# A change to a kernel

A Trainium2 kernel in raw Bass. Each change is traced through the code before it is run; then its result is given, and at the end why.

## The inputs

The reference program's inputs, by name, type and shape:

~~~text
x: float32 [64, 64, 128]
ctx_512: float32 [64, 64, 64]
itok_BxS2xS_0_7: int32 [64, 64, 64]
L0_attn_W_in: float32 [128, 256]
L0_attn_conv_x_w: float32 [128, 1, 4]
L0_attn_conv_x_b: float32 [128]
L0_attn_conv_z_w: float32 [128, 1, 4]
L0_attn_conv_z_b: float32 [128]
L0_attn_W_q: float32 [128, 96]
L0_attn_W_k: float32 [128, 96]
L0_attn_W_v: float32 [128, 192]
L0_attn_W_g: float32 [128, 192]
L0_attn_W_gk: float32 [128, 4]
L0_attn_W_b: float32 [128, 4]
L0_attn_b_b: float32 [4]
L0_attn_A_log: float32 [4]
L0_attn_dt_bias: float32 [4]
L0_attn_g_norm_w: float32 [48]
L0_attn_W_so: float32 [192, 128]
L0_attn_W_out: float32 [256, 128]
L0_xattn_ln1_g: float32 [128]
L0_xattn_ln1_b: float32 [128]
L0_xattn_ln2_g: float32 [128]
L0_xattn_ln2_b: float32 [128]
L0_xattn_a1_wq: float32 [16, 128, 32]
L0_xattn_a1_wk: float32 [16, 128, 32]
L0_xattn_a1_wv: float32 [16, 128, 32]
L0_xattn_a1_li1_w: float32 [512, 128]
L0_xattn_a1_li1_b: float32 [128]
L0_xattn_a1_lnx_g: float32 [128]
L0_xattn_a1_lnx_b: float32 [128]
L0_xattn_a1_lny_g: float32 [128]
L0_xattn_a1_lny_b: float32 [128]
L0_xattn_a1_ln3_g: float32 [128]
L0_xattn_a1_ln3_b: float32 [128]
L0_xattn_a1_li2_w: float32 [128, 512]
L0_xattn_a1_li2_b: float32 [512]
L0_xattn_a1_li3_w: float32 [512, 128]
L0_xattn_a1_li3_b: float32 [128]
L0_xattn_a2_wq: float32 [16, 128, 32]
L0_xattn_a2_wk: float32 [16, 64, 32]
L0_xattn_a2_wv: float32 [16, 64, 32]
L0_xattn_a2_li1_w: float32 [512, 128]
L0_xattn_a2_li1_b: float32 [128]
L0_xattn_a2_lnx_g: float32 [128]
L0_xattn_a2_lnx_b: float32 [128]
L0_xattn_a2_lny_g: float32 [64]
L0_xattn_a2_lny_b: float32 [64]
L0_xattn_a2_ln3_g: float32 [128]
L0_xattn_a2_ln3_b: float32 [128]
L0_xattn_a2_li2_w: float32 [128, 512]
L0_xattn_a2_li2_b: float32 [512]
L0_xattn_a2_li3_w: float32 [512, 128]
L0_xattn_a2_li3_b: float32 [128]
L0_ffn_in_proj_w: float32 [384, 128]
L0_ffn_in_proj_b: float32 [384]
L0_ffn_out_w: float32 [128, 128]
L0_ffn_out_b: float32 [128]
L0_ffn_gate_w: float32 [8, 128]
L0_ffn_gate_b: float32 [8]
L0_ffn_w1: float32 [8, 512, 128]
L0_ffn_b1: float32 [8, 512]
L0_ffn_w2: float32 [8, 128, 512]
L0_ffn_b2: float32 [8, 128]
L0_ffn_ln1_g: float32 [128]
L0_ffn_ln1_b: float32 [128]
L0_ffn_ln2_g: float32 [128]
L0_ffn_ln2_b: float32 [128]
L1_attn_w_qkv: float32 [128, 384]
L1_attn_w_out: float32 [128, 128]
L1_attn_b_out: float32 [128]
L1_xattn_proj_in: float32 [8, 256, 128]
L1_xattn_proj_out: float32 [8, 128, 256]
L1_ffn_Wg: float32 [128, 8]
L1_ffn_W1: float32 [8, 128, 512]
L1_ffn_b1: float32 [8, 512]
L1_ffn_W2: float32 [8, 512, 128]
L1_ffn_b2: float32 [8, 128]
~~~

## The kernel

This version passes the check below. Parts that the changes do not touch are left out, as marked.

~~~python
from contextlib import ExitStack
import numpy as np
import concourse.bass as bass
from concourse import mybir
F32 = mybir.dt.float32
I32 = mybir.dt.int32
ALU = mybir.AluOpType
ACT = mybir.ActivationFunctionType
AX = mybir.AxisListType.X
EPS = 1e-5
NEG = -1e30
NT = 2
W = 128 * NT
NB = 2 * NT
NG = 32 // NT
NS = 4
NP = 8 // NS
def delay(a, b):
    return 60 if a == b else 260 if b == "pe" else 200 if a == "pe" else 140
TL = 1
class Op:
    def __init__(self, eng, fn, waits, sem, ns):
        self.eng, self.fn, self.waits, self.sem, self.ns = eng, fn, waits, sem, ns
        self.used = False
        self.n = None
        self.t = None
class Queues:
    ENG = ("pe", "act", "dve", "pool", "sp")
    def __init__(self):
        self.q = {e: [] for e in self.ENG}
        self.part = {}
        self.slot = -1
    def put(self, eng, fn, *waits, sem=None, ns=150, table=None):
        flat = []
        def add(w):
            if w is None:
                return
            if isinstance(w, Op):
                w.used = True
                flat.append(w)
            else:
                for x in w:
                    add(x)
        add(waits)
        op = Op(eng, fn, flat, sem, ns)
        op.table = table
        self.part.setdefault((eng, self.slot), []).append(op)
        return op
    def merge(self):
# ... lines 50 to 54 left out
        while left:
            best = None
            for k, ops in self.part.items():
                if at[k] == len(ops):
                    continue
                if k not in ready:
                    t = 0.0
                    for w in ops[at[k]].waits:
                        if w.t is None:
                            t = None
                            break
                        t = max(t, w.t + delay(w.eng, k[0]))
                    if t is None:
                        continue
                    ready[k] = t
                start = max(clock[k[0]], ready[k])
                if best is None or (start, ready[k]) < best[0]:
                    best = ((start, ready[k]), k)
            (start, _), k = best
# ... lines 74 to 76 left out
            left -= 1
            if op.table is not None and op.table != table:
                table = op.table
                start += 1283
# ... lines 81 to 83 left out
    def number(self):
        for e in self.ENG:
            n = 0
            for op in self.q[e]:
                if op.sem is None and op.used:
                    n += 1
                    op.n = n
    def emit(self, eng, handle, sems):
        seen = {}
        for op in self.q[eng]:
            need = {}
            for w in op.waits:
                key = w.eng if w.sem is None else w.sem
                val = w.n if w.sem is None else 16
                if need.get(key, 0) < val:
                    need[key] = val
            for key, val in need.items():
                if seen.get(key, 0) < val:
                    seen[key] = val
                    handle.wait_ge(sems[key], val)
            ins = op.fn(handle)
            if op.sem is not None:
                ins.then_inc(sems[op.sem], 16)
            elif op.used:
                ins.then_inc(sems[eng], 1)
def columns(parts):
    at, out = 0, {}
    for name, n in parts:
        out[name] = (at, n)
        at += n
    return out, at
CST, CST_N = columns([
    ("ident", 128), ("le", 128), ("sl", 128), ("nm0", 128), ("nm1", 128), ("nm2", 128), ("nm3", 128), ("nn", 128),
    ("laterT", 64), ("causal", 64), ("m32", 4), ("m8", 16), ("m24", 4), ("tri", 64), ("half", 1), ("one", 1), ("eids", 8),
])
COL, COL_N = columns([
    ("cxw", 4), ("cxb", 1), ("czw", 4), ("czb", 1),
    ("a1_xg", 1), ("a1_xb", 1), ("a1_yg", 1), ("a1_yb", 1), ("a1_3g", 1), ("a1_3b", 1), ("a1_li2b", 4),
    ("a2_xg", 1), ("a2_xb", 1), ("a2_yg", 1), ("a2_yb", 1), ("a2_3g", 1), ("a2_3b", 1), ("a2_li2b", 4),
    ("ipb", 2), ("f_b1", 32), ("g_b1", 32), ("f_b2", 128), ("g_b2", 128),
])
ROW, ROW_N = columns([
    ("ln1g", 128), ("ln1b", 128), ("a1_li1b", 128), ("a1_li3b", 128), ("ln2g", 128), ("ln2b", 128),
    ("a2_li1b", 128), ("a2_li3b", 128), ("vb", 128), ("outb", 128), ("f1g", 128), ("f1b", 128), ("f2g", 128), ("f2b", 128),
    ("bout", 128), ("gnw", 48), ("dtb", 8), ("alog", 4), ("gateb", 8),
])
WA, WA_N = columns([
    ("win", 256), ("wtm", 584), ("wso", 256), ("wout", 256),
    ("a1_wq", 512), ("a1_wk", 512), ("a1_wv", 512), ("a1_li1", 512), ("a1_li2", 512), ("a1_li3", 512),
    ("a2_wq", 512), ("a2_wk", 512), ("a2_wv", 512), ("a2_li1", 512), ("a2_li2", 512), ("a2_li3", 512),
])
WS, WS_N = columns([("ip", 384), ("fo", 128), ("fg", 8), ("qkv", 384), ("lo", 128), ("wg", 8)])
WM_N = 8192
WX_N = 4096
def build(nc, x, ctx, itok, cst, col, row, wa, ws, wf, wx, wl, out):
    Q = Queues()
    put = Q.put
    es = ExitStack()
    with es:
        def sb(name, cols, dt=F32):
            return es.enter_context(nc.sbuf_tensor(name, [128, cols], dt))
        X = sb("X", 32 * 128)
# ... lines 146 to 151 left out
        EA = sb("EA", 4)
        AR_N = 35200
        AR = sb("AR", AR_N)
        PS = es.enter_context(nc.psum_tensor("PS", [128, 8, 512], F32))
        names = list(Queues.ENG)
        dma_names = []
        def c(name, a=0, b=None):
            o, n = CST[name]
            return Cs[:, o + a:o + (n if b is None else b)]
        def cl(name, j=0):
            o, n = COL[name]
            return Cl[:, o + j:o + j + 1]
        def rw(name):
            o, n = ROW[name]
            return Rw[:, o:o + n]
        def w_a(name):
            o, n = WA[name]
            return R0[:, o:o + n]
        def w_s(name):
            o, n = WS[name]
            return Wsm[:, o:o + n]
        ID = c("ident")
        def dma(dst, src, *waits):
            name = f"d{len(dma_names)}"
            dma_names.append(name)
            return put("sp", lambda e: e.dma_start(dst, src), *waits, sem=name)
        def cost(eng, o):
            n = 1
            for d in o.shape[1:]:
                n *= d
            return {"act": 100 + 0.8 * n, "dve": 70 + 1.04 * n, "pool": 60 + 2.2 * n, "pools": 100 + 4.0 * n, "pow": 180 * n}[eng]
        def mm(o, l, r, start, stop, *w):
            return put("pe", lambda e: e.matmul(o, l, r, start=start, stop=stop), *w, ns=1.75 * max(int(np.prod(r.shape[1:])), 64))
        def tr(o, i, *w):
            n = i.shape[0]
            return put("pe", lambda e: e.transpose(o, i, ID[0:n, 0:n]), *w, ns=107)
        def act(o, i, f, *w, bias=0.0, scale=1.0):
            return put("act", lambda e: e.activation(o, i, f, bias=bias, scale=scale), *w, ns=cost("act", o) + (60 if not isinstance(scale, float) else 0),
                       table=f if f in (ACT.Exp, ACT.Silu, ACT.Gelu, ACT.Ln) else None)
        def tt(eng, o, a, b, op, *w):
            return put(eng, lambda e: e.tensor_tensor(o, a, b, op), *w, ns=cost("pow" if op == ALU.pow else eng, o))
        def ts(eng, o, a, s1, s2, op0, op1, *w):
            if op1 is None:
                return put(eng, lambda e: e.tensor_scalar(o, a, s1, None, op0), *w, ns=cost("pools" if eng == "pool" else eng, o))
            return put(eng, lambda e: e.tensor_scalar(o, a, s1, s2, op0, op1), *w, ns=cost("pools" if eng == "pool" else eng, o))
        def stt(o, a, s, b, op0, op1, *w):
            return put("dve", lambda e: e.scalar_tensor_tensor(out=o, in0=a, scalar=s, in1=b, op0=op0, op1=op1), *w, ns=cost("dve", o))
        def red(o, a, op, *w):
            return put("dve", lambda e: e.tensor_reduce(o, a, AX, op), *w, ns=cost("dve", a))
        def cp(eng, o, a, *w):
            if eng == "act":
                return act(o, a, ACT.Copy, *w)
            return put(eng, lambda e: e.tensor_copy(o, a), *w, ns=cost(eng, o))
        def bc(ap, dim, n):
            return ap.unsqueeze(dim).broadcast_to(list(ap.shape[:dim]) + [n] + list(ap.shape[dim:]))
        class Slot:
            def __init__(self, i):
                self.i = i
                self.turn = 0
                self.free = [[] for _ in range(NP)]
                self.end = []
                self.base, self.size = 0, 0
                self.at = 0
            def one(self):
                b = self.turn % NP
                self.turn += 1
                return b, PS[:, NP * self.i + b, :], self.free[b]
            def two(self):
                if self.turn % 2:
                    self.turn += 1
                b = self.turn % NP
                self.turn += 2
                p = NP * self.i + b
                return b, PS[:, p:p + 2, :].rearrange("p a n -> p (a n)"), self.free[b] + self.free[b + 1]
            def read(self, b, tok, n=1):
                for j in range(n):
                    self.free[b + j] = [tok] if isinstance(tok, Op) else list(tok)
            def reset(self):
                self.at = self.base
            def buf(self, n):
                a = self.at
                self.at += n
                assert self.at <= self.base + self.size, (self.at - self.base, self.size)
                return AR[:, a:a + n]
# ... lines 236 to 247 left out
        def stats(src, n, st, mv, rs, *w):
            last = []
            for t in range(n):
                a = put("dve", lambda e, t=t: e.bn_stats(st[:, t, :], src[:, t, :]), *w)
                last.append(a)
            ag = [put("dve", lambda e, t=t: e.bn_aggr(mv[:, t, :], st[:, t, :]), last[t]) for t in range(n)]
            a = ts("dve", rs, mv[:, :, 1], EPS, None, ALU.add, None, ag)
            half = c("half").broadcast_to([128, n])
            b = tt("pool", rs, rs, half, ALU.pow, a, t_cst)
            return ag[-1], b
        def norm(dst, src, n, mv, rs, *w, eng="dve"):
            return [ts(eng, dst[:, t, :], src[:, t, :], mv[:, t, 0:1], rs[:, t:t + 1], ALU.subtract, ALU.mult, *w)
                    for t in range(n)]
        def v3(ap, a):
            return ap.rearrange("p (a b) -> p a b", a=a)
        def flip(s, src, waits, outs):
# ... lines 264 to 266 left out
            for t in range(NT):
                last = tr(ps[0:n, 128 * t:128 * t + 128], src[:, t, :], fr, waits[t] if len(waits) == NT else waits, t_cst)
            done = []
            for eng, o, sc, bi, w in outs:
                if sc is None:
                    done.append(cp(eng, o, ps[0:n, :], last, w))
                elif eng == "act":
                    done.append(act(o, ps[0:n, :], ACT.Identity, last, w, t_col, done[-1:], bias=bi, scale=sc))
                else:
                    done.append(ts(eng, o, ps[0:n, :], sc, bi, ALU.mult, ALU.add, last, w, t_col, done[-1:]))
            s.read(b, done)
            return done
        class Small:
            def __init__(self, s):
                self.st = v3(s.buf(6 * NT), NT)
                self.mv = v3(s.buf(2 * NT), NT)
                self.rs = s.buf(NT)
        def quads(s, D, project, tail, qm, kF, V, v_done, B, oT, scale, mode):
            NA = 2 * NB
            qv = qm.rearrange("p (b j s) -> p b j s", b=NB, j=4)
            P, mx, sm, PT = B["P"], B["mx"], B["sm"], B["PT"]
            P3 = P.rearrange("p (a t) -> p a t", t=64)
            def scores(tok):
                b, S, fr = s.one()
                for i in range(NB):
                    for j in range(4):
                        p, h = j // 2, 64 * (j % 2)
                        last = mm(S[h:h + 64, p * W + i * 64:p * W + i * 64 + 64], qv[:, i, j, :],
                                  kF[:, 64 * i:64 * i + 64], True, True, fr, tok)
                B["qm_free"] = [last]
                return b, S, last
            nxt = scores(project(0))
            yield
            done = []
            for g in range(4):
                b, S, last = nxt
                S3 = S.rearrange("p (a t) -> p a t", t=64)
                if mode == "causal":
                    a = tt("dve", P3, S3, bc(c("causal"), 1, NA), ALU.add, last, B["P_free"])
                    s.read(b, a)
                    m = red(mx, P3, ALU.max, a, B["mx_free"])
                    a = tt("dve", P3, P3, bc(mx, 2, 64), ALU.subtract, m)
                else:
                    m = red(mx, S3, ALU.max, last, B["mx_free"])
                    a = tt("dve", P3, S3, bc(mx, 2, 64), ALU.subtract, m, B["P_free"])
                    s.read(b, a)
                B["mx_free"] = [a]
                e = act(P, P, ACT.Exp, a, scale=scale)
                yield
                if g < 3:
                    tok = project(g + 1)
                r = red(sm, P3, ALU.add, e, B["sm_free"])
                r = put("dve", lambda e_: e_.reciprocal(sm, sm), r, ns=119)
                yield
                b, T, fr = s.one()
                for i in range(NB):
                    last = tr(T[:, 128 * i:128 * i + 128], P[:, 128 * i:128 * i + 128], fr, e)
                B["P_free"] = [last, r]
                if mode == "later":
                    t0 = tt("dve", v3(PT, NA), v3(T, NA), bc(c("laterT"), 1, NA), ALU.mult, last, B["PT_free"])
                else:
                    t0 = cp("act", PT, T, last, B["PT_free"])
                s.read(b, t0)
                yield
                b, O, fr = s.one()
                for p in range(2):
                    for i in range(NT):
                        col0 = (i * 2 + p) * 4 * D
                        last = mm(O[:, col0:col0 + 4 * D], PT[:, p * W + i * 128:p * W + i * 128 + 128],
                                  V[:, i, :, (4 * g + 2 * p) * D:(4 * g + 2 * p + 2) * D], True, True, fr, t0, v_done)
                B["PT_free"] = [last]
                if g < 3:
                    nxt = scores(tok)
                h0 = 0 if D == 32 else 4 * g
                part = []
                for be in range(2):
                    for pi in range(2):
                        i0 = O[64 * pi:64 * pi + 64, 0:8 * NT * D].rearrange(
                            "p (i a e h d) -> p i a e h d", i=NT, a=2, e=2, h=2)[:, :, :, be, pi, :]
                        o0 = oT[64 * be:64 * be + 64, :, :].rearrange(
                            "p i (h d) -> p i h d", d=D)[:, :, h0 + pi:h0 + pi + 3:2, :]
                        r0 = sm[64 * pi:64 * pi + 64, :].rearrange("p (a i e) -> p i a e", a=2, i=NT)[:, :, :, be]
                        part.append(tt("dve", o0, i0, bc(r0, 3, D), ALU.mult, last, r, B["oT_free"]))
                s.read(b, part)
                B["sm_free"] = part
                B["o_done"] = part
                done += part
                if tail is not None:
                    tail(g)
                yield
            B["o_done"] = done
        def zero_half(V, *w):
            return [put("dve", lambda h, e=e: h.memset(V[64 * e:64 * e + 64, :, 1 - e, :], 0.0), *w, ns=500) for e in range(2)]
        def attn_bufs(s):
            return {"P": s.buf(2 * W), "mx": s.buf(2 * NB), "sm": s.buf(2 * NB), "PT": s.buf(2 * W),
                    "P_free": [], "mx_free": [], "sm_free": [], "PT_free": [], "qm_free": [], "oT_free": []}
        def mha(s, pf, xin, xin_done, xb, B, U, mode, ystuff):
            sm = U["small"]
            zx, zy = U["zx"], U["zy"]
            ag, rs = stats(xin, NT, sm.st, sm.mv, sm.rs, xin_done)
            yield
            nz = norm(U["z"], xin, NT, sm.mv, sm.rs, ag, rs)
            t_xb = tt("pool", xb, xin, bc(rw(pf + "_li1b"), 1, NT), ALU.add, xin_done, t_row, U["xb_free"])
            yield
            outs = [("act", zx, cl(pf + "_xg"), cl(pf + "_xb"), U["z_free"])]
            if ystuff is None:
                outs.append(("dve", zy, cl(pf + "_yg"), cl(pf + "_yb"), U["z_free"]))
            d = flip(s, U["z"], nz, outs)
            t_zx = d[0]
            if ystuff is None:
                t_zy = d[1]
                KY = 128
            else:
                yT, t_y = ystuff
                t_zy = flip(s, yT, t_y, [("act", zy[0:64, :], cl(pf + "_yg")[0:64], cl(pf + "_yb")[0:64], U["z_free"])])[0]
                KY = 64
            yield
            V = U["V"]
            v_done = []
            for t in range(NT):
                b, ps, fr = s.one()
                m = mm(ps, zy[0:KY, 128 * t:128 * t + 128], w_a(pf + "_wv")[0:KY, :], True, True, fr, t_zy, t_wa1)
                eng = "act" if t % 2 else "dve"
                part = [cp(eng, V[64 * e:64 * e + 64, t, e, :], ps[64 * e:64 * e + 64, :], m) for e in range(2)]
                v_done += part
                s.read(b, part)
            yield
            oF_done = []
            oT = U["oT"]
            def project(g):
                b, ps, fr = s.one()
                ps = ps[:, 0:W]
                m = mm(ps, w_a(pf + "_wq")[:, 128 * g:128 * g + 128], zx, True, True, fr, t_zx, t_wa1)
                qv = U["qm"].rearrange("p (b j s) -> p b j s", b=NB, j=4)
                q_done = []
                for j in range(4):
                    i0 = ps.rearrange("p (b s) -> p b s", b=NB)
                    if g % 2:
                        q_done.append(act(qv[:, :, j, :], i0, ACT.Copy, m, B["qm_free"], scale=c("m32", j, j + 1)))
                    else:
                        q_done.append(ts("dve", qv[:, :, j, :], i0, c("m32", j, j + 1), None, ALU.mult, None, m, B["qm_free"]))
                s.read(b, q_done)
                b, ps, fr = s.one()
                ps = ps[:, 0:W]
                m = mm(ps, w_a(pf + "_wk")[0:KY, 128 * g:128 * g + 128], zy[0:KY, :], True, True, fr, t_zy)
                k_done = cp("act", U["kF"], ps, m, B["qm_free"])
                s.read(b, k_done)
                return q_done, k_done
            def tail(g):
                b, ps, fr = s.one()
                for t in range(NT):
                    m = tr(ps[:, 128 * t:128 * t + 128], oT[:, t, :], fr, B["o_done"])
                B["oT_free"] = [m]
                oF_done.append(cp("act", U["oF"][:, W * g:W * g + W], ps[:, 0:W], m))
                s.read(b, oF_done[-1])
            yield from quads(s, 32, project, tail, U["qm"], U["kF"], V, [v_done, U["vz"]], B, oT, 32 ** -0.5, mode)
            b, ps, fr = s.one()
            for t in range(NT):
                for g in range(4):
                    m = mm(ps[:, 128 * t:128 * t + 128], U["oF"][:, W * g + 128 * t:W * g + 128 * t + 128],
                           w_a(pf + "_li1")[:, 128 * g:128 * g + 128], g == 0, g == 3, fr, oF_done)
            yield
# ... lines 429 to 438 left out
            yield
            h = U["oF"]
            h_done = []
            for f in range(4):
# ... lines 443 to 455 left out
        def delta(s, G):
# ... lines 457 to 460 left out
            xF = s.buf(W)
            pad = [v3(s.buf(NB * 68), NB) for _ in range(2)]
            cv = [s.buf(W) for _ in range(2)]
            qk = v3(s.buf(NT * 288), NT)
# ... lines 465 to 470 left out
            AT = [s.buf(512) for _ in range(TL)]
            MT = [s.buf(512) for _ in range(TL)]
            XX = [s.buf(512) for _ in range(TL)]
            XT = [s.buf(512) for _ in range(TL)]
            PP = [s.buf(512) for _ in range(TL)]
            ET = [s.buf(512) for _ in range(TL)]
            UU = [s.buf(192) for _ in range(TL)]
            RR = [s.buf(192) for _ in range(TL)]
            o = v3(s.buf(NT * 192), NT)
            sq = o
            sq_o = v3(km[:, 0:192 * NT], NT)
            oF = kq
            yF = cv[0]
            xi = Xv[:, NT * G:NT * G + NT, :]
# ... lines 485 to 495 left out
            for i in range(2):
                b, ps, fr = s.one()
                ps = ps[:, 0:W]
                m = mm(ps, w_a("win")[:, 128 * i:128 * i + 128], xF, True, True, fr, t_xF, t_wa0)
                ev = cp("act", pad[i][:, :, 1:65], ps.rearrange("p (b s) -> p b s", b=NB), m)
                s.read(b, ev)
                wn, bn = ("cxw", "cxb") if i == 0 else ("czw", "czb")
                o3 = v3(cv[i], NB)
                a = ts("dve", o3, pad[i][:, :, 0:64], cl(wn, 0), cl(bn), ALU.mult, ALU.add, ev, z0, t_col)
                for j in range(1, 4):
# ... lines 506 to 574 left out
            for half in range(NT // TL):
                tl = list(range(TL * half, TL * half + TL))
                T = {}
                for i, t in enumerate(tl):
                    GR = v3(PP[i], 4)
# ... lines 580 to 609 left out
                for lv in range(1, 4):
# ... lines 611 to 621 left out
                    for i, t in enumerate(tl):
# ... lines 623 to 630 left out
                        if lv < 3:
# ... lines 632 to 634 left out
                            for h in range(4):
                                m = tr(ps[:, 128 * h:128 * h + 128], XX[i][:, 128 * h:128 * h + 128], fr, T["x", i])
                            T["xt", i] = cp("act", XT[i], ps, m)
                            s.read(b, T["xt", i])
                        else:
# ... lines 640 to 645 left out
                for it in range(4):
                    for i, t in enumerate(tl):
                        src = bv[:, t, :] if it == 0 else RR[i]
                        b, ps, fr = s.one()
                        for h in range(4):
                            m = mm(ps[:, 48 * h:48 * h + 48], XT[i][:, 128 * h:128 * h + 128], src[:, 48 * h:48 * h + 48],
                                   True, True, fr, T["r", i], T["xt", i])
                        T["u", i] = cp("act", UU[i], ps[:, 0:192], m, ufree if it == 0 else T["um", i])
                        s.read(b, T["u", i])
                        T["rm", i] = m
# ... lines 656 to 667 left out
                for i, t in enumerate(tl):
                    b, ps, fr = s.one()
                    for h in range(4):
                        m = mm(ps[:, 48 * h:48 * h + 48], MT[i][:, 128 * h:128 * h + 128], UU[i][:, 48 * h:48 * h + 48],
                               True, True, fr, T["u", i], T["mm", i])
                    o_done.append(cp("act", o[:, t, :], ps[:, 0:192], m))
                    s.read(b, o_done[-1])
                ufree = list(o_done)
                yield
            a = tt("pool", sq_o, o, o, ALU.mult, o_done, t_kb)
            a = red(v3(rn[:, 0:4 * NT], NT), sq_o.rearrange("p t (h d) -> p t h d", d=48), ALU.add, a, t_kb)
            a = ts("dve", rn[:, 0:4 * NT], rn[:, 0:4 * NT], 1.0 / 48, EPS, ALU.mult, ALU.add, a)
            a = tt("pool", rn[:, 0:4 * NT], rn[:, 0:4 * NT], c("half").broadcast_to([128, 4 * NT]), ALU.pow, a)
            yield
            o16 = o.rearrange("p t (h d) -> p (t h) d", d=48)
# ... lines 683 to 687 left out
            for t in range(NT):
                m = tr(ps[:, 128 * t:128 * t + 128], o[:, t, 0:128], fr, a)
            f0 = cp("act", oF[:, 0:W], ps[:, 0:W], m)
            s.read(b, f0)
            b, ps, fr = s.one()
            for t in range(NT):
                m = tr(ps[0:64, 128 * t:128 * t + 128], o[:, t, 128:192], fr, a)
            f1 = cp("act", oF[0:64, W:2 * W], ps[0:64, 0:W], m)
            s.read(b, f1)
            yield
            b, ps, fr = s.one()
            ps = ps[:, 0:W]
            mm(ps, w_a("wso")[:, 0:128], oF[:, 0:W], True, False, fr, f0)
            m = mm(ps, w_a("wso")[0:64, 128:256], oF[0:64, W:2 * W], False, True, f1)
            y = cp("act", yF, ps, m, e_vg, e_qk)
            s.read(b, y)
            yield
# ... lines 705 to 707 left out
                m = mm(ps[:, 128 * t:128 * t + 128], cv[1][:, 128 * t:128 * t + 128], w_a("wout")[:, 128:256], False, True, s_done)
            a = tt("dve", xi, v3(ps[:, 0:W], NT), xi, ALU.add, m)
            s.read(b, a)
            xw[G] = [a]
            s.end = [a]
            yield
        def xattn(s, G):
            s.reset()
            end = s.end
            sm = Small(s)
            sm2 = Small(s)
            x1 = v3(s.buf(W), NT)
            x3 = v3(s.buf(W), NT)
            eT = v3(s.buf(64 * NT), NT)
            U = {"small": sm, "z": v3(s.buf(W), NT), "zx": s.buf(W), "zy": s.buf(W), "V": s.buf(1024 * NT).rearrange("p (t e n) -> p t e n", t=NT, e=2),
                 "qm": s.buf(4 * W), "kF": s.buf(W), "oT": v3(s.buf(W), NT), "oF": s.buf(4 * W),
                 "xo": v3(s.buf(W), NT), "z_free": [], "xb_free": [], "xo_free": []}
            xb = v3(s.buf(W), NT)
            B = attn_bufs(s)
            vz = zero_half(U["V"], end)
            xi = Xv[:, NT * G:NT * G + NT, :]
            t_e = dma(eT, ctx[W * G:W * (G + 1), :].rearrange("(t p) d -> p t d", p=128), end)
            ag, rs = stats(xi, NT, sm.st, sm.mv, sm.rs, xw[G], end)
            r2 = s.buf(NT)
            a = tt("pool", r2, sm.rs, sm.rs, ALU.mult, rs, end)
            a = tt("pool", r2, r2, sm.mv[:, :, 1], ALU.mult, a)
            a = ts("pool", r2, r2, EPS, None, ALU.add, None, a)
            a = tt("pool", r2, r2, c("half").broadcast_to([128, NT]), ALU.pow, a)
            a = tt("pool", sm.rs, sm.rs, r2, ALU.mult, a)
            yield
            nz = norm(x1, xi, NT, sm.mv, sm.rs, ag, a)
# ... lines 739 to 742 left out
            yield
            U["vz"] = vz
            yield from mha(s, "a1", x1, a, xb, B, U, "later", None)
            b, ps, m, t_r = U["res"]
# ... lines 747 to 762 left out
        def small_attn(s, src, src_done, wqkv, qb, kb, vb, mode, waits, N):
            qF, kF, V, qm, oT, B = N["qF"], N["kF"], N["V"], N["qm"], N["oT"], N["B"]
            b, ps, fr = s.one()
            ps = ps[:, 0:W]
            m = mm(ps, wqkv[:, 0:128], src, True, True, fr, src_done, waits)
            if qb is None:
                tq = cp("act", qF, ps, m)
            else:
                tq = act(qF, ps, ACT.Identity, m, bias=qb)
            s.read(b, tq)
            b, ps, fr = s.one()
            ps = ps[:, 0:W]
            m = mm(ps, wqkv[:, 128:256], src, True, True, fr, src_done)
            if kb is None:
                tk = cp("dve", kF, ps, m)
            else:
                tk = ts("dve", kF, ps, kb, None, ALU.add, None, m)
            s.read(b, tk)
            yield
            b, ps, fr = s.one()
            for t in range(NT):
                m = mm(ps[:, 128 * t:128 * t + 128], src[:, 128 * t:128 * t + 128], wqkv[:, 256:384], True, True, fr)
            tv = []
            for e in range(2):
                r = slice(64 * e, 64 * e + 64)
                if vb is None:
                    tv.append(cp("act", V[r, :, e, :], v3(ps[r, 0:W], NT), m))
                else:
                    tv.append(tt("dve", V[r, :, e, :], v3(ps[r, 0:W], NT), bc(vb[r], 1, NT), ALU.add, m))
            s.read(b, tv)
            tv = tv + N["vz"]
            yield
            def project(g):
                qv = qm.rearrange("p (b j s) -> p b j s", b=NB, j=4)
                qd = []
                for j in range(4):
                    i0 = qF.rearrange("p (b s) -> p b s", b=NB)
                    mk = c("m8", 4 * g + j, 4 * g + j + 1)
                    if j < 3:
                        qd.append(act(qv[:, :, j, :], i0, ACT.Copy, tq, B["qm_free"], scale=mk))
                    else:
                        qd.append(ts("dve", qv[:, :, j, :], i0, mk, None, ALU.mult, None, tq, B["qm_free"]))
                return qd, tk
            yield from quads(s, 8, project, None, qm, kF, V, tv, B, oT, N["scale"], mode)
            done = B["o_done"]
            b, ps, fr = s.one()
            for t in range(NT):
                m = tr(ps[:, 128 * t:128 * t + 128], oT[:, t, :], fr, done)
            N["o"] = (b, ps, m)
            yield
        def small_bufs(s, scale):
            V = s.buf(2 * W).rearrange("p (t e n) -> p t e n", t=NT, e=2)
            return {"qF": s.buf(W), "kF": s.buf(W), "V": V, "vz": zero_half(V, s.end), "qm": s.buf(4 * W), "oT": v3(s.buf(W), NT),
                    "B": attn_bufs(s), "scale": scale}
        def gates(s, lg, gt, waits, cmp, aux, n):
            c4 = cmp.rearrange("p (t e f) -> p t e f", t=n, e=8)
            tri = c("tri").rearrange("p (e f) -> p e f", e=8)
            rk = v3(aux[:, 0:8 * n], n)
            mx, sm = aux[:, 8 * n:9 * n], aux[:, 9 * n:10 * n]
            last = []
            for t in range(n):
                lf = bc(lg[:, t, :], 1, 8)
                le_ = bc(lg[:, t, :], 2, 8)
                a = tt("dve", c4[:, t], lf, le_, ALU.is_equal, waits)
                a = tt("dve", c4[:, t], c4[:, t], tri, ALU.mult, a)
                b = tt("dve", cmp2(s)[:, t], lf, le_, ALU.is_gt, waits)
                last.append(tt("dve", c4[:, t], c4[:, t], cmp2(s)[:, t], ALU.add, a, b))
            a = red(rk, c4, ALU.add, last)
            a = ts("dve", rk, rk, 1.5, None, ALU.is_lt, None, a)
            m = red(mx, lg, ALU.max, waits)
            b = tt("dve", gt, lg, bc(mx, 2, 8), ALU.subtract, m)
            e = act(gt, gt, ACT.Exp, b)
            e = tt("dve", gt, gt, rk, ALU.mult, e, a)
            r = red(sm, gt, ALU.add, e)
            r = put("dve", lambda h: h.reciprocal(sm, sm), r)
            return tt("dve", gt, gt, bc(sm, 2, 8), ALU.mult, r)
        def cmp2(s):
            return s.cmp2
        def experts(s, tF, t_done, gt, g_done, WE, t_w, b1, b2, acc, acc_done, hb, gT, nf, end):
            nh = len(hb)
            w1 = WE[0].rearrange("p (e f) -> p e f", e=8)
            w2 = WE[1].rearrange("p (e f d) -> p e f d", e=8, f=nf)
            if b2 is not None:
                b, ps, fr = s.one()
                for t in range(NT):
                    m = tr(ps[0:8, 128 * t:128 * t + 128], gt[:, t, :], fr, g_done)
                a = cp("act", gT[0:8, :], ps[0:8, 0:W], m, end)
                s.read(b, a)
                b, ps, fr = s.one()
# ... lines 852 to 859 left out
            def second(e, hd):
                h = hb[e % nh]
                b, ps, fr = s.one()
                for t in range(NT):
                    for f in range(nf):
                        m = mm(ps[:, 128 * t:128 * t + 128], h[:, W * f + 128 * t:W * f + 128 * t + 128],
                               w2[:, e, f, :], f == 0, f == nf - 1, fr, hd)
                hfree[e % nh] = [m]
                for t in range(NT):
                    acc_t[t] = stt(acc[:, t, :], ps[:, 128 * t:128 * t + 128], gt[:, t, e:e + 1], acc[:, t, :],
                                   ALU.mult, ALU.add, m, g_done, acc_t[t])
                s.read(b, list(acc_t))
            for e in range(8):
                hd = []
                for f in range(nf):
# ... lines 875 to 877 left out
                    o = hb[e % nh][:, W * f:W * f + W]
                    bi = b1[:, nf * e + f:nf * e + f + 1] if b1 is not None else 0.0
                    if f % 4 == 3:
                        a = ts("dve", o, ps, bi, 0.0, ALU.add, ALU.max, m, hfree[e % nh])
                    else:
                        a = act(o, ps, ACT.Relu, m, hfree[e % nh], bias=bi)
                    s.read(b, a)
                    hd.append(a)
                    if f % 2:
                        yield
                if pend is not None:
                    second(*pend)
                    yield
# ... lines 891 to 895 left out
        def sweep(gen, size, base):
            for i, s in enumerate(slots):
                s.base, s.size = base + i * size, size
                Q.slot = i
                mine = list(range(i, NG, NS))
                if i % 2 and len(gen) > 1:
                    order = [(gen[0], mine[0])]
                    for a, b in zip(mine, mine[1:]):
# ... lines 904 to 911 left out
        def join():
            both = [t for s in slots for t in s.end]
            for s in slots:
                s.end = list(both)
            return both
        sweep([delta, xattn], AR_N // NS, 0)
        ph1 = join()
        WM = AR[:, 0:8192]
        WX = AR[:, 8192:12288]
        CF = AR[:, 12288:16384]
        SF = WX
# ... lines 923 to 948 left out
        def across(s, G):
            s.reset()
            N = small_bufs(s, 8 ** -0.5)
# ... lines 952 to 964 left out
        def moe_bufs(s):
            s.cmp2 = s.buf(64 * NT).rearrange("p (t e f) -> p t e f", t=NT, e=8)
            return {"small": Small(s), "z": v3(s.buf(W), NT), "x": v3(s.buf(W), NT), "xF": s.buf(W),
                    "cmp": s.buf(64 * NT), "aux": s.buf(10 * NT), "lg": v3(s.buf(8 * NT), NT), "gt": v3(s.buf(8 * NT), NT),
                    "h": [s.buf(4 * W) for _ in range(2)], "gT": s.buf(W)}
        def ffn0(s, G):
            s.reset()
            U = moe_bufs(s)
# ... lines 973 to 1013 left out
        def attn1(s, G):
# ... lines 1015 to 1017 left out
            N = small_bufs(s, 128 ** -0.5)
# ... lines 1019 to 1038 left out
        def xattn1(s, G):
            s.reset()
            U = moe_bufs(s)
# ... lines 1042 to 1055 left out
            for e in range(8):
                a = stt(pr, iti, float(e), cx, ALU.is_equal, ALU.mult, t_c, t_i, prf)
                a = red(U["gt"][:, :, e], pr, ALU.add, a)
                prf = [a]
                gd.append(a)
# ... lines 1061 to 1066 left out
        def ffn1(s, G):
            s.reset()
            U = moe_bufs(s)
# ... lines 1070 to 1078 left out
            for t in range(NT):
                m = mm(ps[:, 8 * t:8 * t + 8], U["xF"][:, 128 * t:128 * t + 128], w_s("wg"), True, True, fr, t_F)
            l = cp("dve", U["lg"], v3(ps[:, 0:8 * NT], NT), m)
            s.read(b, l)
            gd = gates(s, U["lg"], U["gt"], [l], U["cmp"], U["aux"], NT)
# ... lines 1084 to 1096 left out
        sems = {n: es.enter_context(nc.semaphore("s_" + n)) for n in names + dma_names}
# ... lines 1098 to 1101 left out
        def _(e):
            Q.emit("pe", e, sems)
        @block.vector
        def _(e):
            Q.emit("dve", e, sems)
        @block.scalar
        def _(e):
            Q.emit("act", e, sems)
        @block.gpsimd
        def _(e):
            Q.emit("pool", e, sems)
        @block.sync
        def _(e):
            Q.emit("sp", e, sems)
            for st in stores:
                e.wait_ge(sems[st.sem], 16)
ctxk_holder = [None]
def constants():
    p = np.arange(128)
    r, q = p[:, None], p[None, :]
    same = (r // 64) == (q // 64)
    parts = {"ident": r == q, "le": same & (r <= q), "sl": same & (q < r)}
    for lv in range(4):
        n = 2 ** lv
        parts[f"nm{lv}"] = -1.0 * (((r // (2 * n)) == (q // (2 * n))) & ((q // n) % 2 == 1) & ((r // n) % 2 == 0))
    parts["nn"] = -1.0 * (same & (r // 16 < q // 16))
    t = np.arange(64)[None, :]
    parts["laterT"] = (r % 64) > t
    parts["causal"] = NEG * (t > (r % 64))
    parts["m32"] = (r // 32) == np.arange(4)[None, :]
    parts["m8"] = (r // 8) == np.arange(16)[None, :]
    parts["m24"] = (r // 24) == np.arange(4)[None, :]
    e = np.arange(8)
    parts["tri"] = np.broadcast_to((e[None, :] < e[:, None]).reshape(1, 64), (128, 64))
    parts["half"] = np.full((128, 1), -0.5)
    parts["one"] = np.full((128, 1), 1.0)
    parts["eids"] = np.broadcast_to(e[None, :], (128, 8))
    return np.concatenate([np.asarray(parts[n], np.float32).reshape(128, -1) for n in CST], axis=1)
def kernel(**inputs):
    import numpy as _np
    import concourse.bacc as _bacc
    from concourse import mybir as _mybir
    from concourse.bass_utils import run_bass_kernel_spmd as _run
    I = {k: _np.asarray(v) for k, v in inputs.items() if hasattr(v, "shape")}
    def rows(a, n=128):
        a = a.reshape(a.shape[0], -1)
        if a.shape[0] == n:
            return a
        return _np.concatenate([a, _np.zeros((n - a.shape[0], a.shape[1]), a.dtype)], axis=0)
    def split(a, n):
        return a.reshape(n, 128, -1).transpose(1, 0, 2).reshape(128, -1)
    A, Xn, Fn = "L0_attn_", "L0_xattn_", "L0_ffn_"
    wa = {"win": I[A + "W_in"],
          "wtm": _np.concatenate([I[A + n] for n in ("W_v", "W_g", "W_gk", "W_b", "W_q", "W_k")], axis=1),
          "wso": _np.concatenate([I[A + "W_so"][:128], rows(I[A + "W_so"][128:])], axis=1),
          "wout": split(I[A + "W_out"], 2)}
    col = {"cxw": I[A + "conv_x_w"][:, 0, :], "cxb": I[A + "conv_x_b"][:, None],
           "czw": I[A + "conv_z_w"][:, 0, :], "czb": I[A + "conv_z_b"][:, None]}
    for pf in ("a1", "a2"):
        k = Xn + pf + "_"
        for n in ("wq", "wk", "wv"):
            wa[pf + "_" + n] = rows(I[k + n].transpose(1, 0, 2).reshape(I[k + n].shape[1], 512))
        wa[pf + "_li1"] = split(I[k + "li1_w"], 4)
        wa[pf + "_li2"] = I[k + "li2_w"]
        wa[pf + "_li3"] = split(I[k + "li3_w"], 4)
        for n, m in (("xg", "lnx_g"), ("xb", "lnx_b"), ("yg", "lny_g"), ("yb", "lny_b"), ("3g", "ln3_g"), ("3b", "ln3_b")):
            col[pf + "_" + n] = rows(I[k + m][:, None])
        col[pf + "_li2b"] = I[k + "li2_b"].reshape(4, 128).T
    col["ipb"] = I[Fn + "in_proj_b"][:256].reshape(2, 128).T
    col["f_b1"] = I[Fn + "b1"].reshape(32, 128).T
    col["g_b1"] = I["L1_ffn_b1"].reshape(32, 128).T
    col["f_b2"] = rows(I[Fn + "b2"])
    col["g_b2"] = rows(I["L1_ffn_b2"])
    row = {"ln1g": Xn + "ln1_g", "ln1b": Xn + "ln1_b", "a1_li1b": Xn + "a1_li1_b", "a1_li3b": Xn + "a1_li3_b",
           "ln2g": Xn + "ln2_g", "ln2b": Xn + "ln2_b", "a2_li1b": Xn + "a2_li1_b", "a2_li3b": Xn + "a2_li3_b",
# ... lines 1177 to 1188 left out
    v2 = I["L1_ffn_W2"].reshape(8, 4, 128, 128).transpose(2, 0, 1, 3).reshape(128, -1)
    def pack(parts, order):
        return _np.ascontiguousarray(_np.concatenate([parts[n] for n in order], axis=1))
    arrays = {
        "x": I["x"].reshape(4096, 128),
# ... lines 1194 to 1205 left out
    for name, a in arrays.items():
        a = _np.ascontiguousarray(a)
        feeds[f"in_{name}"] = a
        ap[name] = nc.dram_tensor(f"in_{name}", a.shape, _mybir.dt.from_np(a.dtype), kind="ExternalInput").ap()
    out = nc.dram_tensor("out_0", (4096, 128), _mybir.dt.float32, kind="ExternalOutput").ap()
# ... lines 1211 to 1216 left out
~~~

## The check

Each version is built for the chip and then run in the instruction-level simulator with its race detector on. The run must end, and the outputs must be finite and agree with the reference within bounds. A version can fail by a data race, a semaphore race, a deadlock, NaN or inf, wrong values, a read of memory that it has not written, or a refusal by the build. The simulator fills memory that was never written with NaN and refuses most reads of bytes that still belong to an earlier tile.

## Change 1, to the kernel above

~~~diff
--- before.py
+++ after.py
@@ -114,7 +114,7 @@
     return out, at
 CST, CST_N = columns([
     ("ident", 128), ("le", 128), ("sl", 128), ("nm0", 128), ("nm1", 128), ("nm2", 128), ("nm3", 128), ("nn", 128),
-    ("laterT", 64), ("causal", 64), ("m32", 4), ("m8", 16), ("m24", 4), ("tri", 64), ("half", 1), ("one", 1), ("eids", 8),
+    ("laterT", 64), ("causal", 64), ("m8", 4), ("m24", 4), ("tri", 64), ("half", 1), ("one", 1), ("eids", 8),
 ])
 COL, COL_N = columns([
     ("cxw", 4), ("cxb", 1), ("czw", 4), ("czb", 1),
@@ -283,33 +283,35 @@
                 self.rs = s.buf(NT)
         def quads(s, D, project, tail, qm, kF, V, v_done, B, oT, scale, mode):
             NA = 2 * NB
-            qv = qm.rearrange("p (b j s) -> p b j s", b=NB, j=4)
             P, mx, sm, PT = B["P"], B["mx"], B["sm"], B["PT"]
             P3 = P.rearrange("p (a t) -> p a t", t=64)
+            P4 = P.rearrange("p (z a t) -> p z a t", z=2, t=64)
+            mx4 = v3(mx, 2)
             def scores(tok):
-                b, S, fr = s.one()
+                b, S, fr = s.two()
+                last = [None] * 4
                 for i in range(NB):
                     for j in range(4):
-                        p, h = j // 2, 64 * (j % 2)
-                        last = mm(S[h:h + 64, p * W + i * 64:p * W + i * 64 + 64], qv[:, i, j, :],
-                                  kF[:, 64 * i:64 * i + 64], True, True, fr, tok)
-                B["qm_free"] = [last]
+                        p, h, rows = j // 2, 64 * (j % 2), slice(32 * j, 32 * j + 32)
+                        last[j] = mm(S[h:h + 64, 512 * p + i * 64:512 * p + i * 64 + 64], qm[rows, 64 * i:64 * i + 64],
+                                  kF[rows, 64 * i:64 * i + 64], True, True, fr, tok)
+                B["qm_free"] = last
                 return b, S, last
             nxt = scores(project(0))
             yield
             done = []
             for g in range(4):
                 b, S, last = nxt
-                S3 = S.rearrange("p (a t) -> p a t", t=64)
+                S4 = v3(S, 2)[:, :, 0:W].rearrange("p z (a t) -> p z a t", t=64)
                 if mode == "causal":
-                    a = tt("dve", P3, S3, bc(c("causal"), 1, NA), ALU.add, last, B["P_free"])
-                    s.read(b, a)
+                    a = tt("dve", P4, S4, bc(bc(c("causal"), 1, NB), 1, 2), ALU.add, last, B["P_free"])
+                    s.read(b, a, 2)
                     m = red(mx, P3, ALU.max, a, B["mx_free"])
                     a = tt("dve", P3, P3, bc(mx, 2, 64), ALU.subtract, m)
                 else:
-                    m = red(mx, S3, ALU.max, last, B["mx_free"])
-                    a = tt("dve", P3, S3, bc(mx, 2, 64), ALU.subtract, m, B["P_free"])
-                    s.read(b, a)
+                    m = red(mx4, S4, ALU.max, last, B["mx_free"])
+                    a = tt("dve", P4, S4, bc(mx4, 3, 64), ALU.subtract, m, B["P_free"])
+                    s.read(b, a, 2)
                 B["mx_free"] = [a]
                 e = act(P, P, ACT.Exp, a, scale=scale)
                 yield
@@ -332,25 +334,29 @@
                 for p in range(2):
                     for i in range(NT):
                         col0 = (i * 2 + p) * 4 * D
-                        last = mm(O[:, col0:col0 + 4 * D], PT[:, p * W + i * 128:p * W + i * 128 + 128],
-                                  V[:, i, :, (4 * g + 2 * p) * D:(4 * g + 2 * p + 2) * D], True, True, fr, t0, v_done)
+                        if D == 32:
+                            Vi = V[:, i, :, (4 * g + 2 * p) * D:(4 * g + 2 * p + 2) * D]
+                        else:
+                            Vi = V[:, i, :, :].rearrange("p e (j g d) -> p e j g d", j=4, g=4)[:, :, 2 * p:2 * p + 2, g, :]
+                        last = mm(O[:, col0:col0 + 4 * D], PT[:, p * W + i * 128:p * W + i * 128 + 128], Vi, True, True, fr, t0, v_done)
                 B["PT_free"] = [last]
-                if g < 3:
-                    nxt = scores(tok)
-                h0 = 0 if D == 32 else 4 * g
                 part = []
                 for be in range(2):
                     for pi in range(2):
                         i0 = O[64 * pi:64 * pi + 64, 0:8 * NT * D].rearrange(
                             "p (i a e h d) -> p i a e h d", i=NT, a=2, e=2, h=2)[:, :, :, be, pi, :]
                         o0 = oT[64 * be:64 * be + 64, :, :].rearrange(
-                            "p i (h d) -> p i h d", d=D)[:, :, h0 + pi:h0 + pi + 3:2, :]
+                            "p i (h d) -> p i h d", d=D)[:, :, pi:pi + 3:2, :] if D == 32 else \
+                            oT[64 * be:64 * be + 64, :, :].rearrange(
+                            "p i (h d) -> p i h d", d=D)[:, :, g + 4 * pi:g + 4 * pi + 9:8, :]
                         r0 = sm[64 * pi:64 * pi + 64, :].rearrange("p (a i e) -> p i a e", a=2, i=NT)[:, :, :, be]
                         part.append(tt("dve", o0, i0, bc(r0, 3, D), ALU.mult, last, r, B["oT_free"]))
                 s.read(b, part)
                 B["sm_free"] = part
                 B["o_done"] = part
                 done += part
+                if g < 3:
+                    nxt = scores(tok)
                 if tail is not None:
                     tail(g)
                 yield
@@ -397,14 +403,7 @@
                 b, ps, fr = s.one()
                 ps = ps[:, 0:W]
                 m = mm(ps, w_a(pf + "_wq")[:, 128 * g:128 * g + 128], zx, True, True, fr, t_zx, t_wa1)
-                qv = U["qm"].rearrange("p (b j s) -> p b j s", b=NB, j=4)
-                q_done = []
-                for j in range(4):
-                    i0 = ps.rearrange("p (b s) -> p b s", b=NB)
-                    if g % 2:
-                        q_done.append(act(qv[:, :, j, :], i0, ACT.Copy, m, B["qm_free"], scale=c("m32", j, j + 1)))
-                    else:
-                        q_done.append(ts("dve", qv[:, :, j, :], i0, c("m32", j, j + 1), None, ALU.mult, None, m, B["qm_free"]))
+                q_done = [cp("dve" if g % 2 == 0 else "act", U["qm"], ps, m, B["qm_free"])]
                 s.read(b, q_done)
                 b, ps, fr = s.one()
                 ps = ps[:, 0:W]
@@ -720,7 +719,7 @@
             x3 = v3(s.buf(W), NT)
             eT = v3(s.buf(64 * NT), NT)
             U = {"small": sm, "z": v3(s.buf(W), NT), "zx": s.buf(W), "zy": s.buf(W), "V": s.buf(1024 * NT).rearrange("p (t e n) -> p t e n", t=NT, e=2),
-                 "qm": s.buf(4 * W), "kF": s.buf(W), "oT": v3(s.buf(W), NT), "oF": s.buf(4 * W),
+                 "qm": s.buf(W), "kF": s.buf(W), "oT": v3(s.buf(W), NT), "oF": s.buf(4 * W),
                  "xo": v3(s.buf(W), NT), "z_free": [], "xb_free": [], "xo_free": []}
             xb = v3(s.buf(W), NT)
             B = attn_bufs(s)
@@ -793,15 +792,11 @@
             tv = tv + N["vz"]
             yield
             def project(g):
-                qv = qm.rearrange("p (b j s) -> p b j s", b=NB, j=4)
-                qd = []
-                for j in range(4):
-                    i0 = qF.rearrange("p (b s) -> p b s", b=NB)
-                    mk = c("m8", 4 * g + j, 4 * g + j + 1)
-                    if j < 3:
-                        qd.append(act(qv[:, :, j, :], i0, ACT.Copy, tq, B["qm_free"], scale=mk))
-                    else:
-                        qd.append(ts("dve", qv[:, :, j, :], i0, mk, None, ALU.mult, None, tq, B["qm_free"]))
+                mk = c("m8", g, g + 1)
+                if g % 2:
+                    qd = act(qm, qF, ACT.Copy, tq, B["qm_free"], scale=mk)
+                else:
+                    qd = ts("pool", qm, qF, mk, None, ALU.mult, None, tq, B["qm_free"])
                 return qd, tk
             yield from quads(s, 8, project, None, qm, kF, V, tv, B, oT, N["scale"], mode)
             done = B["o_done"]
@@ -812,7 +807,7 @@
             yield
         def small_bufs(s, scale):
             V = s.buf(2 * W).rearrange("p (t e n) -> p t e n", t=NT, e=2)
-            return {"qF": s.buf(W), "kF": s.buf(W), "V": V, "vz": zero_half(V, s.end), "qm": s.buf(4 * W), "oT": v3(s.buf(W), NT),
+            return {"qF": s.buf(W), "kF": s.buf(W), "V": V, "vz": zero_half(V, s.end), "qm": s.buf(W), "oT": v3(s.buf(W), NT),
                     "B": attn_bufs(s), "scale": scale}
         def gates(s, lg, gt, waits, cmp, aux, n):
             c4 = cmp.rearrange("p (t e f) -> p t e f", t=n, e=8)
@@ -1128,8 +1123,7 @@
     t = np.arange(64)[None, :]
     parts["laterT"] = (r % 64) > t
     parts["causal"] = NEG * (t > (r % 64))
-    parts["m32"] = (r // 32) == np.arange(4)[None, :]
-    parts["m8"] = (r // 8) == np.arange(16)[None, :]
+    parts["m8"] = (r // 8) % 4 == np.arange(4)[None, :]
     parts["m24"] = (r // 24) == np.arange(4)[None, :]
     e = np.arange(8)
     parts["tri"] = np.broadcast_to((e[None, :] < e[:, None]).reshape(1, 64), (128, 64))
~~~

### Trace

1. The hunks in order.
 - CST loses `m32` and narrows `m8` from 16 columns to 4.
 - `quads`: `qv` goes, and `P4` and `mx4` come. `scores` takes `s.two()`, multiplies 32-row slices of `qm` and `kF`, and writes `S[h:h+64, 512 * p + ...]`; `last` becomes a list of four.
 - The softmax reads `S4` over two banks and frees both with `s.read(b, a, 2)`.
 - The value product takes a strided `Vi` for D = 8, and `o0` takes heads `g + 4*pi` in steps of 8.
 - `nxt = scores(tok)` moves from before `part` to after `done += part`, still ahead of `tail(g)`.
 - `project` in `mha` becomes a single copy to `qm`; `project` in `small_attn` becomes a single mask multiply on act or pool.
 - `qm` shrinks from `4 * W` to `W` in two places.
 - `constants` drops `m32` and builds `m8` as `(r // 8) % 4`.

2. Constants. `pack`-style concatenation in `constants` follows the order of `CST`, so `m8` has 4 columns on both sides. The printed uses of `m32` and the 16-wide `m8` are all replaced. Buffers only shrink, so no space sum is needed.

3. Head arithmetic for D = 8. Row slice j holds rows 32j to 32j+31, which are heads 4j to 4j+3. Mask column g keeps rows where (r // 8) % 4 = g, that is head 4j + g. With j = 2a + pi the head is g + 4pi + 8a. `o0` takes `g + 4 * pi:g + 4 * pi + 9:8`: for g = 0, pi = 0 heads 0 and 8; for g = 1, pi = 1 heads 5 and 13; for g = 3, pi = 1 heads 7 and 15, with slice end 16, inside the 16 heads. `Vi` views 128 columns as (j 4, g 4, d 8) and takes j = 2p and 2p+1, giving [128, 2, 2, 8], 32 columns, equal to 4 * D. Values agree.

4. Head arithmetic for D = 32. Row slice j of `wq` columns 128g to 128g+127 is one head, so contracting only those 32 rows equals the old masked product over 128 rows. `Vi` and `o0` keep the old heads. Consistent.

5. Shapes. W = 256 and NB = 4. `S` is [128, 1024]; `v3(S, 2)[:, :, 0:W]` is [128, 2, 256], then [128, 2, 4, 64]. `mx4` is [128, 2, 4], and its broadcast is [128, 2, 4, 64]. The causal mask becomes [128, 4, 64], then [128, 2, 4, 64]. All match `P4`. Each matmul writes 64 columns within one bank (p = 1 starts at 512). Reads of two banks by the Vector engine name one PSUM tensor input, as allowed.

6. Operands on engines. The pool multiply reads `qF` and `m8` and writes `qm`, all SBUF, so it meets the rule that GpSimd has no PSUM access. In `mha` the copy from PSUM goes to dve or act. The row slices start at 0, 32, 64 and 96 and the outputs at 0 and 64, the positions at which the Trainium skill's TensorE page puts tiles.

7. Waits for the four row tiles. Does one tile's last product go unwaited? `last[j]` is the i = 3 product of each row tile, and all four are passed to `tt` or `red`, so each increments `pe`; `emit` waits for the largest number, a count that needs all four. `B["qm_free"] = last` covers the overwrite of `qm`. Closed for the readers.

8. Do two row tiles meet in one bank? j = 0 and j = 1 both write bank p = 0, on partitions 0-63 and 64-127; j = 2 and j = 3 do so in bank 1. The skill's PSUM page measures a collision for different row tiles on the same bank and quadrant, while AWS's guide there speaks of the same bank. Here the quadrants are disjoint. The measured rule gives no collision; a stricter check would be a possibility only.

9. Bank bookkeeping. NS = 4, so NP = 2 and a slot owns two banks. `two()` always gives b = 0 and takes both. Turn parity within one g of `mha`: after `scores`, turn is even. `project(g + 1)` takes banks 0 and 1 after `s.read(b, a, 2)`; T takes bank 0; O takes bank 1. Turn is even again. `s.read` for T sets `free[0]` to t0, and for O sets `free[1]` to `part`. For g = 0 `scores(tok)` then waits for t0 and `part` and fills both banks. So far closed.

10. Who uses a bank while that S is pending? Directly after it comes `tail(g)`, which in `mha` runs `b, ps, fr = s.one()`. Turn is even, so b = 0, the first bank of the S just written. `two()` does not change `free`, so `fr` is `free[0]`, still t0 of the current g. The transposes `tr(ps[:, 128 * t:128 * t + 128], oT[:, t, :], fr, B["o_done"])` wait for t0 and `part` only, both of which `scores` has already waited for.

11. The overwrite. t = 0 and t = 1 write columns 0 to 255 on all 128 partitions of bank 0, which is exactly the p = 0 half of S: heads j = 0 and 1 of g = 1. On the PE queue they follow the score products with no wait on a reader of S.

12. Does any wait close it from the reader's side? The reader for g = 1 in mode "later" is `red(mx4, S4, ALU.max, last, B["mx_free"])`, then `tt("dve", P4, S4, ..., m, B["P_free"])`. `last` is the four score products, which precede the transposes; `mx_free` and `P_free` date from g = 0. None names the tail's transposes or its copy. So PE writes bank 0 while the Vector engine may read it, with nothing ordering them in either direction. In the old code `scores` took one bank and `tail` the other, by odd and even turns, so the pair did not meet there.

13. Trips. It happens for g = 0, 1 and 2 of each `mha`; at g = 3 no `scores` is pending and `tail` is harmless. `small_attn` passes `None` for `tail`, so it escapes. `part` of the left-out lines of `merge` and `xattn` cannot add a wait to these operations, whose wait lists are printed in full.

14. Weighing. The pair in steps 10 to 12 is unordered on every schedule, occurs in the first sweep, and touches the same bank and the same bytes. If the transposes also land first, the scores of two heads are replaced by transposed outputs and the values go wrong; but the race detector meets the unordered pair itself. Step 8 is a weaker possibility of the same class. The forecast is a data race in PSUM between the tail's transposes on PE and the Vector engine's reads of S.

Verdict before the run: it fails with a data race (chance of passing: 4 in 100).

### Result

The version failed with a data race.

~~~text
PsumBankConflict: PSUM bank conflict (core 0): DVE READ(PS) and the earlier PE WRITE(PS) both use PSUM bank 0, partitions 0-31, and nothing orders them: the earlier instruction is PE instruction #780 and engine DVE is only synchronized with PE instructions through #778.
Prior Instruction I-1071 :  PE Matmult out=[dt.float32@PS_set+128:[[4096, 128], [1, 128]]] in=[dt.float32@Cs_set:[[1234, 128], [1, 128]], dt.float32@AR_set+4132:[[35200, 128], [1, 128]]] start_tensor_calc=True stop_tensor_calc=True is_transpose=True tile_size=(128, 128) tile_position=(0, 0)  update:S[s_pe]++1
Current Instruction I-19777 : DVE TensorReduce wait:S[s_pe]>=246 out=[dt.float32@AR_set+6308:[[35200, 128], [1, 8]]] in=[dt.float32@PS_set:[[4096, 128], [512, 2], [64, 4], [1, 64]]] op=AluOpType.max axis=AxisListType.X  update:S[s_dve]++1
~~~

## Trying a fix

Steps 10 to 12 found it: PE #780 is a `tail` transpose into bank 0, and the DVE TensorReduce over two banks is `red(mx4, S4, ...)`, synchronized only through #778. `tail(g)` must precede `scores(tok)`, whose `two()` then waits for the tail's copy.

~~~diff
--- before.py
+++ after.py
@@ -356,8 +356,8 @@
                 B["o_done"] = part
                 done += part
+                if tail is not None:
+                    tail(g)
                 if g < 3:
                     nxt = scores(tok)
-                if tail is not None:
-                    tail(g)
                 yield
             B["o_done"] = done
~~~

After O the turn is even, so `tail` takes bank 0 behind `t0` and frees it with its copy. `two()` rounds the odd turn up and waits for that copy and for `part`, so nothing of the slot writes a pending S. No buffer grows and no wait points forward. What remains is a fault the stop hid: row tiles sharing a bank, or the Pool mask multiply in `small_attn`. Both look closed, so a pass is likely. Chance of passing: 83 in 100.

The patched version passed the check.

The run confirms that the new order builds and passes, and that the stop hid no second fault that the check finds; it was not run on a chip. The patch cures the fault: `tail`'s copy frees bank 0 before `two()` takes it. It gives up an overlap: the next scores, which in the failing version already waited for `part`, now also wait for the tail's transposes and copy. `small_attn` passes no `tail`, so the same slip has no second printed place.

## Why change 1 failed

The deciding rule, missing order between a PE write and a DVE read in one PSUM bank and quadrant, comes from the message and the code. Before the change adjacent single-bank turns kept `scores` and `tail` apart.

A chip can be harmed (not run): transposes that land before the read replace scores in the same bytes, and the Trainium skill's PSUM page says that a write and a read of one bank and quadrant at the same time raise `PSUM_COLLISION` and spoil the read.

The trace in hindsight. The forecast was right. Steps 10 to 12 decided it.

Step 9 is false past g = 0 in "T takes bank 0; O takes bank 1" and "Turn is even again": in the failing version, after the `tail` of g = 0, turn is odd, so `project(g + 1)` takes bank 1 first, then bank 0; T takes bank 1 and O bank 0. The next `two()` then skips a turn. In that layout "`s.read` for T sets `free[0]` to t0" also fails: `free[0]` holds `part`, so step 10's "still t0 of the current g" is false for g = 1 and 2. For g = 0 both steps hold, and the finding stands for g = 0, 1 and 2, since `two()` always starts at bank 0. In the patched version the layout of step 9 does hold for T and O in every g, because `two()` makes the turn even after `tail`.

The doubt of step 8 is not settled for a chip; the patched version keeps those row tiles.

To carry over. When a producer is issued earlier than its consumer and its bank is freed only when the consumer is queued, check every allocation between the two: with two banks per slot, a two-bank result leaves none for a one-bank user in between.
